# A change to a kernel

A Trainium2 kernel in raw Bass. Each change is traced through the code before it is run; then its result is given, and at the end why.

## The inputs

From the reference program:

~~~python
kernel_name = 'mk_decoder_preln_d1_seqx_r8_6490e1'
~~~

The reference program's inputs, by name, type and shape:

~~~text
x: float32 [16, 128, 256]
ctx_512: float32 [16, 128, 64]
L0_attn_Wr: float32 [256, 256]
L0_attn_br: float32 [256]
L0_attn_Wk: float32 [256, 256]
L0_attn_bk: float32 [256]
L0_attn_Wv: float32 [256, 256]
L0_attn_bv: float32 [256]
L0_attn_Wg: float32 [256, 256]
L0_attn_bg: float32 [256]
L0_attn_Wo: float32 [256, 256]
L0_attn_bo: float32 [256]
L0_attn_ln_g: float32 [256]
L0_attn_ln_b: float32 [256]
L0_attn_maa_k: float32 [256]
L0_attn_maa_v: float32 [256]
L0_attn_maa_r: float32 [256]
L0_attn_maa_g: float32 [256]
L0_attn_time_decay: float32 [32]
L0_attn_time_faaaa: float32 [32]
L0_xattn_Wq: float32 [256, 256]
L0_xattn_Wkv_expand: float32 [512, 64]
L0_xattn_Wout: float32 [256, 256]
L0_ffn_router_w: float32 [8, 256]
L0_ffn_w_gate: float32 [8, 256, 176]
L0_ffn_w_up: float32 [8, 256, 176]
L0_ffn_w_down: float32 [8, 176, 256]
L0_ffn_sw_gate: float32 [256, 704]
L0_ffn_sw_up: float32 [256, 704]
L0_ffn_sw_down: float32 [704, 256]
L0_ffn_shared_gate_w: float32 [256]
~~~

## The kernel

This version passes the check below. Parts that the changes do not touch are left out, as marked.

~~~python
from contextlib import ExitStack
import concourse.bass as bass
from concourse import mybir
F32 = mybir.dt.float32
F32R = mybir.dt.float32r
BF16 = mybir.dt.bfloat16
I32 = mybir.dt.int32
ALU = mybir.AluOpType
ACT = mybir.ActivationFunctionType
AX = mybir.AxisListType.X
P = 128
NEG = -1.0e30
def decoder_layer(nc, x, ctx_in, Wr, br, Wk, bk, Wv, bv, Wg, bg, Wo, bo, ln_g, ln_b,
                  maa_k, maa_v, maa_r, maa_g, time_decay, time_faaaa, Wq, Wkv, Wout,
                  router_w, w_gate, w_up, w_down, sw_gate, sw_up, sw_down, shared_gate_w, out):
    B, T, C = x.shape
    H = time_decay.shape[0]
    N = C // H
    L = ctx_in.shape[2]
    XH = 16
    XD = C // XH
    E, _, I = w_gate.shape
    SI = sw_gate.shape[1]
    KC = C // P
    GB = 4
    NG = B // GB
    GT = GB * T
    HT = GT // 2
    NR = E * I
    NF = NR + SI
    FB = -(-NF // P)
    FP = FB * P
    FN = 2 * FB
    TICKS = FN + 3
    LN_EPS = 1e-5
    GN_EPS = 1e-5 * 64
    assert T == P and KC == 2 and GT == 512 and N == 8 and XD == 16 and NF - (FB - 1) * P == 64
    es = ExitStack()
    with es:
        def sb(name, shape, dt):
            return es.enter_context(nc.sbuf_tensor(name, shape, dt))
        def sb_with_view(name, view, shape):
            at = -(-nc.sbuf_base // 32) * 32
            t = sb(name, shape, F32R)
            return t, nc.alloc_sbuf_tensor_at(view, shape, F32, offset=at)
        def sem(name):
            return es.enter_context(nc.semaphore(name))
# ... lines 48 to 64 left out
        bvB = sb("bvB", [P, C], F32)
        boB = sb("boB", [P, C], F32)
        cols = sb("cols", [P, 9, KC], F32)
        BR, BK, BG, LNG, LNB, MR, MK, MV, MG = range(9)
# ... lines 69 to 71 left out
        headsel = sb("headsel", [P, KC, P], F32)
# ... lines 73 to 78 left out
        CWS = 3
# ... lines 80 to 89 left out
        A = sb("A", [P, 10240], F32)
# ... lines 91 to 94 left out
        XX = A[:, 2048:3072].rearrange("p (k b t) -> p k b t", k=KC, b=GB)
        vt = tokx
        gact = A[:, 3072:4096].rearrange("p (k n) -> p k n", k=KC)
        VW = 4 * N
# ... lines 99 to 106 left out
        xvp = A[:, R2 + 2048:R2 + 4096].rearrange("p (b h n) -> p b h n", b=GB, h=XH)
        QT = GT // 2
        ysb = rT
        def y_part_of(e):
            return A[:, e * QT:(e + 1) * QT]
        cT = A[:, 1024:1024 + HT]
        gn_var = A[:, 1024 + GT:1024 + GT + P]
        gn_y = A[:, 1024 + GT + P:1024 + GT + 2 * P]
# ... lines 115 to 122 left out
        def score_base(g, b):
            return 4 * (b % 2) if g == 0 else 0
        def weights_of(g, b):
            return pex2 if g == 0 and b % 2 else pex
        def attend_bank(g, b):
            return score_base(g, b) if g == 0 else 4
        tok2 = A[:, 5120:6144].rearrange("p (b c) -> p b c", b=GB)
        S = sb("S", [P, 400], F32)
        taken = [0]
        def small(n, w):
            taken[0] += n * w
            return S[:, taken[0] - n * w:taken[0]].rearrange("p (n w) -> p n w", n=n)
# ... lines 135 to 149 left out
        b_mean = A[:, R2 + 3912:R2 + 3912 + H]
        cwD = nc.dram_tensor("cw_rows", (NG, E + 1, GT), F32, kind="Internal").ap()
        PSB = es.enter_context(nc.psum_tensor("bank", [P, 8, 512], F32))
        PS = [PSB[:, i, :] for i in range(8)]
# ... lines 154 to 156 left out
        bias_in = sem("bias_in")
# ... lines 158 to 166 left out
        head_step = sem("head_step")
# ... lines 168 to 208 left out
        y_normed = sem("y_normed")
# ... lines 210 to 213 left out
        vp_ready = sem("vp_ready")
        xvp_zero = sem("xvp_zero")
        kbd_ready = sem("kbd_ready")
        xvp_ready = sem("xvp_ready")
# ... lines 218 to 260 left out
        R_EXP = 14
        R_STEPS = 20
        GN_STEPS = 13
        HEADVAR_MADE = 2 + 1 + 3
        CONSTS = HEADVAR_MADE + 1 + 3 * GB + 2 + 2 + E + 9 + 3
        block = es.enter_context(nc.Block())
        sq = [Wr, Wk, Wv, Wg, Wo, Wq, Wout]
        W_V, W_O, W_Q, W_OUT, W_KV, W_RT = 2, 4, 5, 6, 7, 8
# ... lines 269 to 272 left out
        W_BANK = [0, 1, 5, 6, 7, 0, 1, 6, 7]
        W_SINCE = {W_Q: 0, W_OUT: 1, W_KV: 3, W_RT: W_O}
        W_EARLY = 4
        SCORE_BANKS = [0, 1, 2, 3, 5, 6, 7]
        def taken_by_act(n):
            return n + 1 if n < W_V else n
        wd = w_down.rearrange("e i h -> (e i) h")
        RB = NR // P
        SB = SI // P
        FW = [(wGh, wGl, rawG, 0), (wGh, wGl, rawG, 1), (wUh, wUl, rawU, 0), (wUh, wUl, rawU, 1)]
        FD = [(0, 6), (6, RB), (RB, RB + SB)]
        NFW = len(FW) + len(FD) + 1
        def split_part(n, pool_side):
            if n < 4:
                hi, lo, raw, k = FW[n]
                w = slice(FCUT, NF) if pool_side else slice(0, FCUT)
                return hi[:, k, w], lo[:, k, w], raw[:, k, w]
            if n < 7:
                j0, j1 = FD[n - 4]
                cut = j0 + 2 * (j1 - j0) // 3
                w = slice(cut, j1) if pool_side else slice(j0, cut)
                return wDh[:, w, :], wDl[:, w, :], rawD[:, w, :]
            return wDh[0:64, FB - 1, :], wDl[0:64, FB - 1, :], rawD[0:64, FB - 1, :]
        FCUT = 2 * NF // 3
        def split_hi(n):
            if n < 4:
                hi, lo, raw, k = FW[n]
                return hi[:, k, 0:NF], raw[:, k, 0:NF]
            if n < 7:
                j0, j1 = FD[n - 4]
                return wDh[:, j0:j1, :], rawD[:, j0:j1, :]
            return wDh[0:64, FB - 1, :], rawD[0:64, FB - 1, :]
        def expert_rows(j):
            cuts = sorted({j * P, min((j + 1) * P, NF)} | {n * I for n in range(1, E + 1) if j * P < n * I < (j + 1) * P})
            return [(a - j * P, b - j * P, min(a // I, E)) for a, b in zip(cuts, cuts[1:])]
        def cw_bank(g):
            return 6 if g + 1 < NG else 1
        CW_DMAS = [len(expert_rows(n % FB)) for n in range(FN)]
        def cwb_landed(g, n):
            c = g * FN + n
            return 16 * sum(CW_DMAS[m % FN] for m in range(c % CWS, c + 1, CWS))
        LAST_C = (NG - 1) * FN
        AHEAD = 10
        SILU_AHEAD = 8
        LAST_BANKS = [5, 6, 2, 3, 4]
        LAST_HB, LAST_HT, LAST_CW = 12, 6, 8
        hb_last = A[:, R2:R2 + LAST_HB * HT].rearrange("p (s n) -> p s n", s=LAST_HB)
        cwb_last = A[:, LAST_HT * 2 * HT:LAST_HT * 2 * HT + LAST_CW * HT].rearrange("p (s n) -> p s n", s=LAST_CW)
        def last_cwb_landed(n):
            return 16 * sum(CW_DMAS[m] for m in range(n % LAST_CW, n + 1, LAST_CW))
        POINTS = ["n0", "n1", "n2", "n3", "n4", "n5"] + [f"x{b}{p}" for b in range(GB) for p in "abc"] + ["y0", "r0", "r1", "r2", "r3"]
        COUNT = dict(n0=1, n1=2, n2=2, n3=2, n4=2, n5=1, y0=1, r0=2, r1=1, r2=1, r3=2)
# ... lines 325 to 328 left out
        def ticks_at(g, point):
            first = sum(COUNT[p] for p in POINTS[:POINTS.index(point)])
            return range(first, first + COUNT[point])
        SPLIT_AT_END = dict(act=("y0",) + tuple(f"x{b}b" for b in range(GB)), pool=("n2", "y0") + tuple(f"x{b}b" for b in range(GB)))
        def split_late(engine, g, n):
            return 1 <= n <= FN and not any(n - 1 == ticks_at(g, p)[-1] for p in SPLIT_AT_END[engine])
        HIGH_AT = dict(n1=(3, 4), n2=(5, 6, 7))
        LOW_AT = dict(n2=(0,), n5=(1, 2, 3), x0a=(4, 5), x2a=(6, 7))
        LOW_POOL_AT = dict(n5=(3,), x1c=(4,), x3c=(5, 6))
        @block.sync
        def _(sp):
            sp.dma_start(tokx, x[0:GB].rearrange("b t c -> t b c")).then_inc(x_in, 16)
            sp.dma_start(td, time_decay.partition_broadcast(P)).then_inc(decay_in, 16)
            for n, v in ((MR, maa_r), (MK, maa_k), (MV, maa_v), (MG, maa_g), (BR, br), (BK, bk), (BG, bg)):
                with nc.allow_non_contiguous_dma(reason="256 values"):
                    sp.dma_start(cols[:, n, :], v.rearrange("(k p) -> p k", p=P)).then_inc(row_in, 16)
            sp.dma_start(tf, time_faaaa.partition_broadcast(P)).then_inc(row_in, 16)
            sp.dma_start(bvB[:], bv.partition_broadcast(P)).then_inc(bias_in, 16)
            for d in range(2):
                sp.dma_start(kv_raw[:, :, d, :], Wkv.rearrange("(o p) l -> p o l", p=P)).then_inc(w_in[W_KV], 16)
            sp.wait_ge(rw_zero, 1)
            sp.dma_start(rw_raw[0:E, :], router_w).then_inc(w_in[W_RT], 16)
            sp.dma_start(rw_raw[E:E + 1, :], shared_gate_w.unsqueeze(0)).then_inc(w_in[W_RT], 16)
            for n, v in ((LNG, ln_g), (LNB, ln_b)):
                with nc.allow_non_contiguous_dma(reason="256 values"):
                    sp.dma_start(cols[:, n, :], v.rearrange("(k p) -> p k", p=P)).then_inc(edge_in, 16)
            sp.dma_start(boB[:], bo.partition_broadcast(P)).then_inc(edge_in, 16)
            for n in range(W_EARLY):
                sp.wait_ge(w_in[n], 16)
            for w, (raw, we, ws) in enumerate(((rawG, w_gate, sw_gate), (rawU, w_up, sw_up))):
# ... lines 359 to 362 left out
            for n, ((j0, j1), src) in enumerate(zip(FD, (wd, wd, sw_down))):
                s0 = (j0 - (RB if j0 >= RB else 0)) * P
                sp.dma_start(rawD[:, j0:j1, :], src[s0:s0 + (j1 - j0) * P, :].rearrange("(j p) c -> p j c", p=P)).then_inc(f_in[4 + n], 16)
            sp.dma_start(rawD[0:64, FB - 1, :], sw_down[SB * P:SI, :]).then_inc(f_in[7], 16)
            def ffn_tick(f, n):
                c = f * FN + n
                if n < FN:
                    if c >= CWS:
                        sp.wait_ge(h_scaled, c - CWS + 1)
                    for a, b, e in expert_rows(n % FB):
                        hs = slice((n // FB) * HT, (n // FB + 1) * HT)
                        sp.dma_start(cwb[a:b, c % CWS, :], cwD[f, e, hs].partition_broadcast(b - a)).then_inc(cwb_in[c % CWS], 16)
                for half, when in ((0, FB + 8), (1, TICKS - 1)):
                    if n == when:
# ... lines 377 to 379 left out
            def point(g, name):
                if g:
                    for n in ticks_at(g, name):
                        ffn_tick(g - 1, n)
# ... lines 384 to 404 left out
            for n in range(FN):
                if n >= LAST_CW:
                    sp.wait_ge(h_scaled, LAST_C + n - LAST_CW + 1)
                for a, b, e in expert_rows(n % FB):
                    hs = slice((n // FB) * HT, (n // FB + 1) * HT)
                    sp.dma_start(cwb_last[a:b, n % LAST_CW, :], cwD[NG - 1, e, hs].partition_broadcast(b - a)).then_inc(last_cwb_in[n % LAST_CW], 16)
                if n == FN - 1:
                    for half in range(2):
# ... lines 413 to 417 left out
        def _(pool):
            done = [0]
            def made(ins):
                done[0] += 1
                ins.then_inc(consts, 1)
                pool.wait_ge(consts, done[0])
# ... lines 424 to 429 left out
            pool.wait_ge(dist_made, 1)
            pool.tensor_scalar(dist, dist, 0.0, None, ALU.max).then_inc(dist_made, 1)
            made(pool.memset(mhalf[:], -0.5))
            made(pool.memset(headvar[:], 1.0 / N))
# ... lines 434 to 438 left out
            VPAD_MADE = done[0]
# ... lines 440 to 450 left out
            def layer_rstd(s, g):
                i = 0 if s == 0 else 1
                pool.wait_ge(ln_mean[s], g * 4 + 4)
                pool.tensor_scalar(ve[:, i, :], mv[:, i, :, 1], LN_EPS, None, ALU.add).then_inc(ln_var[s], 1)
                pool.wait_ge(ln_var[s], g + 1)
                pool.tensor_tensor(rstd[:, i, :], ve[:, i, :], mhalf[:], ALU.pow).then_inc(ln_rstd[s], 1)
            layer_rstd(0, 0)
            def zero_edge(g):
                if g:
                    pool.wait_ge(t_ready, g * 16)
                pool.memset(xnT[:, :, :, 0:1], 0.0).then_inc(edge_zero, 1)
            zero_edge(0)
            def receptance(g, u):
                m, b = u // 4, u % 4
                if b == 0:
                    pool.wait_ge(r_ready, g * 2 + m + 1)
                if u == 0:
                    pool.wait_ge(mask_cols, 1)
                    if g:
                        pool.wait_ge(xn_turned[2], g * 4)
                if u >= 2:
                    pool.wait_ge(s_ready, g * 32 + 4 * (u - 1))
                pool.tensor_tensor(rbd[:, u % 2, :, :], rT[:, m, b * T:(b + 1) * T].unsqueeze(1).to_broadcast([P, 4, T]),
                                   mcol[:].unsqueeze(2).to_broadcast([P, 4, T]), ALU.mult).then_inc(rbd_ready, 1)
            for b in range(GB):
                rows = headsel[32 * b:32 * b + 32]
# ... lines 477 to 485 left out
            def decay_cut_half(n):
                hs = slice(n * H // 2, (n + 1) * H // 2)
                pool.wait_ge(decay_exp, n + 1)
                pool.affine_select(out=decay[:, hs, :], in_=decay[:, hs, :], compare_op=ALU.is_gt, fill=0.0, base=0,
                                   pattern=[[0, H // 2], [1, P]], channel_multiplier=-1).then_inc(decay_cut, 1)
            def diagonal(n):
                hs = slice(H // 2 + n * H // 4, H // 2 + (n + 1) * H // 4)
                pool.wait_ge(decay_cut, 2)
                pool.wait_ge(bonus_made, n + 1)
                pool.tensor_tensor(decay[:, hs, :], decay[:, hs, :], bonus[:, n * H // 4:(n + 1) * H // 4, :], ALU.add).then_inc(decay_high, 1)
            decay_cut_half(0)
            receptance(0, 0)
# ... lines 498 to 501 left out
            def low_part(f, n):
                c = f * FN + n
                pool.wait_ge(h_hi, c + 1)
                pool.tensor_tensor(hT[:, c % 2, 1, :], hb[:, c % 2, :], hT[:, c % 2, 0, :].bitcast(F32),
                                   ALU.subtract).then_inc(h_lo, 1)
            def ffn_tick(f, n):
                if split_late("pool", f + 1, n):
                    low_part(f, n - 1)
                if n < FN:
                    c = f * FN + n
                    pool.wait_ge(gu_used, c + 1)
                    pool.wait_ge(cwb_in[c % CWS], cwb_landed(f, n))
                    pool.tensor_tensor(hb[:, c % 2, :], hb[:, c % 2, :], cwb[:, c % CWS, :], ALU.mult).then_inc(h_scaled, 1)
            def split_low(n):
                pool.wait_ge(f_hi, n + 1)
                hi, lo, raw = split_part(n, True)
                pool.tensor_tensor(lo, raw, hi.bitcast(F32), ALU.subtract).then_inc(f_lo[1], 1)
            def point(g, name):
                if g:
                    for n in ticks_at(g, name):
                        ffn_tick(g - 1, n)
                    if name in SPLIT_AT_END["pool"]:
                        low_part(g - 1, n)
                else:
                    for n in LOW_POOL_AT.get(name, ()):
                        if name == "n5":
                            pool.wait_ge(xn_ready[1], GB)
                        split_low(n)
            for g in range(NG):
# ... lines 531 to 540 left out
                pool.wait_ge(xres_in, g * 16 + 16)
                pool.tensor_tensor(res[:, g % 2], res[:, g % 2], boB[:].unsqueeze(1).to_broadcast([P, GB, C]), ALU.add).then_inc(xbo_ready, 1)
                point(g, "n0")
                pool.wait_ge(y_part, g * 8 + 8)
                for w in range(2):
                    other = slice(XD, 2 * XD) if w == 0 else slice(0, XD)
                    pool.memset(xvp.rearrange("p b (h w) n -> p (b h) w n", w=2)[:, :, w, other], 0.0).then_inc(xvp_zero, 1)
                if g == 0:
                    pool.wait_ge(w_tp, 9)
                    pool.wait_ge(xvp_zero, 2)
                    for t in (wDh, wDl):
                        pool.memset(t[64:P, FB - 1, :].bitcast(F32), 0.0).then_inc(pads, 1)
# ... lines 553 to 581 left out
            def scale_last(n):
                h = hb_last[:, n % LAST_HB, :]
                pool.wait_ge(gu_used, LAST_C + n + 1)
                pool.wait_ge(last_cwb_in[n % LAST_CW], last_cwb_landed(n))
                pool.tensor_tensor(h, h, cwb_last[:, n % LAST_CW, :], ALU.mult).then_inc(h_scaled, 1)
            scale_last(0)
            scale_last(1)
            for n in range(FN):
# ... lines 590 to 592 left out
                pool.tensor_tensor(hT_last[:, n % LAST_HT, 1, :], hb_last[:, n % LAST_HB, :],
                                   hT_last[:, n % LAST_HT, 0, :].bitcast(F32), ALU.subtract).then_inc(h_lo, 1)
        @block.scalar
        def _(act):
# ... lines 597 to 600 left out
            def take_weight(n, dst):
                act.wait_ge(w_tp, n + 1)
                act.activation(dst, PS[W_BANK[n]][:, :].rearrange("p (i o) -> p i o", i=KC), ACT.Copy).then_inc(w_taken, 1)
# ... lines 604 to 606 left out
            def mixed_input(g):
                act.wait_ge(xn_turned[0], g * 4 + 4)
                act.wait_ge(edge_zero, g + 1)
                act.activation(xnT[:, 0, :, 1:T + 1], PS[2][:, :].rearrange("p (b t) -> p b t", b=GB), ACT.Copy).then_inc(xnT_act, 1)
            def take_rk(g, key):
                if g == 0 and not key:
                    act.wait_ge(row_in, 16 * 8)
                for m in range(2) if not key else ():
                    act.wait_ge(proj_done, g * 8 + m + 1)
                    act.activation(rT[:, m, :], PS[4 if m == 0 else 2][:, :], ACT.Identity, bias=cols[:, BR, m:m + 1]).then_inc(r_ready, 1)
                for m in range(2) if key else ():
                    act.wait_ge(proj_done, g * 8 + 2 + m + 1)
                    act.activation(kT[:, m, :], PS[3 + m][:, :], ACT.Identity, bias=cols[:, BK, m:m + 1]).then_inc(k_ready, 1)
            def take_g(g):
                for m in range(2):
                    act.wait_ge(proj_done, g * 8 + 6 + m + 1)
                    act.activation(gact[:, m, :], PS[4 if m == 0 else 2][:, :], ACT.Silu, bias=cols[:, BG, m:m + 1]).then_inc(g_ready, 1)
            def pad_v(g, u):
                half, b = u // 4, u % 4
                if u == 0:
                    act.wait_ge(v_ready, g * 2 + 2)
                    if g == 0:
                        act.wait_ge(consts, HEADVAR_MADE + 1)
                if u >= 2:
                    act.wait_ge(y_part, g * 8 + u - 1)
                act.activation(vpad[:, u % 2, :].rearrange("p (h n) -> p h n", n=VW)[:, :, 0:N],
                               vt[:, b, half * P:(half + 1) * P].rearrange("p (h n) -> p h n", n=N), ACT.Copy).then_inc(vpad_ready, 1)
            def take_y(g, e):
                act.wait_ge(y_part, g * 8 + 2 * (e + 1))
                if e:
                    act.wait_ge(var_done, g * 4 + e)
                act.activation(y_part_of(e), PS[4][:, 0:QT], ACT.Copy).then_inc(y_copied, 1)
                act.activation(y_sq, PS[4][:, 0:QT], ACT.Square).then_inc(y_squared, 1)
            def high_part(f, n):
                c = f * FN + n
                act.wait_ge(h_scaled, c + 1)
                if c >= 2:
                    act.wait_ge(down_done, c - 1)
                act.activation(hT[:, c % 2, 0, :], hb[:, c % 2, :], ACT.Copy).then_inc(h_hi, 1)
            def ffn_tick(f, n):
                if split_late("act", f + 1, n):
                    high_part(f, n - 1)
                if n < FN:
                    c = f * FN + n
                    act.wait_ge(gu_ready, c + 1)
                    if c >= 2:
                        act.wait_ge(h_lo, c - 1)
                    act.activation(hb[:, c % 2, :], PS[5 + c % 2][:, 0:HT], ACT.Silu).then_inc(silu_done, 1)
            def silu_last(n):
                act.wait_ge(gu_ready, LAST_C + n + 1)
                if n >= LAST_HB:
                    act.wait_ge(h_lo, LAST_C + n - LAST_HB + 1)
                act.activation(hb_last[:, n % LAST_HB, :], PS[LAST_BANKS[n % 5]][:, 0:HT], ACT.Silu).then_inc(silu_done, 1)
            def split_high(n):
                act.wait_ge(f_in[n], 32 if n < 4 else 16)
                if n == 4:
                    act.wait_ge(w_tp, 9)
                hi, raw = split_hi(n)
                act.activation(hi, raw, ACT.Copy).then_inc(f_hi, 1)
            def point(g, name):
                if g:
                    for n in ticks_at(g, name):
                        ffn_tick(g - 1, n)
                    if name in SPLIT_AT_END["act"]:
                        if name[0] == "x":
                            act.activation(spare, mhalf[:, 0:1], ACT.Exp).then_inc(exp_table, 1)
                        high_part(g - 1, n)
                else:
                    for n in HIGH_AT.get(name, ()):
                        split_high(n)
            def decay_powers(n):
                if n == 0:
                    act.wait_ge(td_neg, 1)
                    act.wait_ge(dist_made, 2)
                for h in range(n * H // 2, (n + 1) * H // 2):
                    last = act.activation(decay[:, h, :], dist, ACT.Exp, scale=td[:, h:h + 1])
                last.then_inc(decay_exp, 1)
            def bonus_half(n):
                if n == 0:
                    act.wait_ge(row_in, 16 * 8)
                for h in range(n * H // 4, (n + 1) * H // 4):
                    last = act.activation(bonus[:, h, :], ident[:], ACT.Copy, scale=tf[:, H // 2 + h:H // 2 + h + 1])
                last.then_inc(bonus_made, 1)
# ... lines 690 to 738 left out
                def take_maxima(b):
                    act.wait_ge(nm_turned, g * 4 + b + 1)
                    act.activation(nmT[:], PS[score_base(g, b)].bitcast(BF16)[:, 0:P], ACT.Copy).then_inc(nmT_ready, 1)
                def exponentials(b, banks):
                    for i in banks:
                        act.wait_ge(t_ready, g * 16 + 4 * b + i + 1)
                        if i == 0 and b and g:
                            act.wait_ge(o_part, g * 4 + b)
                        elif i == 0 and b >= 2:
                            act.wait_ge(o_part, g * 4 + b - 1)
                        act.activation(weights_of(g, b)[:, i, :], PS[score_base(g, b) + i][:, :], ACT.Exp).then_inc(p_exp, 1)
# ... lines 750 to 800 left out
        def _(pe):
            mm = nc.tensor.matmul
            def turn_weight(n):
# ... lines 804 to 819 left out
                last.then_inc(w_tp, 1)
            def turn_norm(s, g, src, bank):
                for b in range(GB):
                    pe.wait_ge(xn_ready[s], g * 4 + b + 1)
                    for k in range(KC):
                        last = nc.tensor.transpose(PS[bank + k][:, b * T:(b + 1) * T], src[:, b, k * P:(k + 1) * P], ident[:])
                    last.then_inc(xn_turned[s], 1)
            def idle_product(n, bank, early=False):
                for _ in range(n):
                    if early:
                        mm(PS[bank][:, 0:P], ident[:], ident[:], start=True, stop=True)
                    else:
                        mm(PS[bank][:, :], identb[:], identb[:].unsqueeze(1).to_broadcast([P, 4, P]), start=True, stop=True)
            RING = [4, 2, 3]
# ... lines 834 to 856 left out
            def three(out_ap, wh, wl, xh, xl, start, stop, skip=False):
                mm(out_ap, wh, xh, start=start, stop=False, skip_group_check=skip)
                mm(out_ap, wh, xl, start=False, stop=False, skip_group_check=skip)
                return mm(out_ap, wl, xh, start=False, stop=stop, skip_group_check=skip)
# ... lines 861 to 894 left out
            def ffn_tick(f, n):
                if n < FN:
                    gate_up(f, n)
                if 2 <= n < FN + 2:
                    down(f, n - 2)
            def point(g, name):
                if g:
                    for n in ticks_at(g, name):
                        ffn_tick(g - 1, n)
# ... lines 904 to 919 left out
            for g in range(NG):
                def scores(u):
# ... lines 922 to 930 left out
                    for i in range(4):
# ... lines 932 to 940 left out
                        rows = slice(32 * i, 32 * i + 32)
                        mm(PS[SCORE_BANKS[n % 7]][:, :], kT[rows, m, t], rbd[rows, u % 2, :, :], start=True, stop=True).then_inc(s_ready, 1)
                def mixed(u):
                    b, e = u % 4, u // 2
                    if u % 2 == 0 and e:
                        pe.wait_ge(y_squared, g * 4 + e)
                    pe.wait_ge(vpad_ready, g * 8 + u + 1)
                    pe.wait_ge(pt_ready, g * 32 + 4 * u + 4)
                    for j in range(4):
                        for i in range(4):
                            a = (4 * i + j) * VW - j * N
                            last = mm(PS[4][32 * i:32 * i + 32, (b % 2) * T:(b % 2 + 1) * T], vpad[:, u % 2, a:a + VW],
                                      att[:, (u % 2) * 4 + i, j * T:(j + 1) * T], start=j == 0, stop=j == 3, skip_group_check=True)
                    last.then_inc(y_part, 1)
                def variance(e):
                    m, pair = e // 2, e % 2
                    pe.wait_ge(y_squared, g * 4 + e + 1)
                    for q in range(2):
                        b = 2 * pair + q
                        last = mm(PS[4][32 * b:32 * b + 32, (2 + m) * P:(3 + m) * P], headvar[:, m, :], y_sq[:, q * T:(q + 1) * T],
                                  start=True, stop=True, skip_group_check=True)
                    last.then_inc(var_done, 1)
# ... lines 963 to 982 left out
                           skip_group_check=True).then_inc(kp_ready, 1)
                for q in range(2):
                    for e in range(2):
                        rows = slice(L * e, L * e + L)
                        last = mm(PS[3 if e == 0 else 0][:, q * C:(q + 1) * C], cT[rows, q * T:(q + 1) * T], wK[rows, C:2 * C],
                                  start=q == 0, stop=True, skip_group_check=True)
                        if q == 1:
                            last.then_inc(vp_ready, 1)
                point(g, "n1")
                if g == 0:
                    pe.wait_ge(consts, CONSTS)
                    idle_product(10, 7)
                pe.wait_ge(kbd_ready, g * 4 + 4)
                pe.wait_ge(xvp_ready, g * 4 + 4)
                pe.wait_ge(gn_step, g * GN_STEPS + GN_STEPS)
                for m in range(2):
                    for b in range(GB):
                        rows = slice(32 * b, 32 * b + 32)
                        last = mm(PS[b][:, m * P:(m + 1) * P], headsel[rows, m, :], gn_y[rows, :], start=True, stop=True,
                                  skip_group_check=True)
                    last.then_inc(rstd_spread, 1)
                point(g, "n2")
                if g == 0:
                    idle_product(6, 7)
                def out_projection(src, ready, w, banks, done):
                    for q in range(2):
                        for k in range(KC):
                            if q == 0:
                                pe.wait_ge(*ready[k])
                            for b in range(2):
                                t = slice((2 * q + b) * T, (2 * q + b + 1) * T)
                                last = mm(PS[banks[q]][:, b * C:(b + 1) * C], src[:, k, t], w[:, k, :], start=k == 0 and b == 0,
                                          stop=k == 1, skip_group_check=True)
                        last.then_inc(done, 1)
                out_projection(gact, [(y_gated, g * 2 + 1), (y_gated, g * 2 + 2)], wO, (4, 0), wo_ready)
                if g == 0:
                    idle_product(22, 7)
                point(g, "n3")
                point(g, "n4")
                turn_norm(1, g, tok1, 1)
                point(g, "n5")
                pe.wait_ge(xT1_act, g + 1)
# ... lines 1025 to 1051 left out
                def turn_maxima(b):
                    pe.wait_ge(nm_ready, g * 4 + b + 1)
                    nc.tensor.transpose(PS[score_base(g, b)].bitcast(BF16)[:, 0:P], nm2[:].rearrange("p r z h -> p (r z h)"),
                                        identb[:]).then_inc(nm_turned, 1)
# ... lines 1056 to 1157 left out
        def _(dve):
            tt, ts, stt = nc.vector.tensor_tensor, nc.vector.tensor_scalar, nc.vector.scalar_tensor_tensor
            def pair(bank):
                return bank[:, :].rearrange("p (b c) -> p b c", b=2)
            def half_stats(s, src, q):
                i = 0 if s == 0 else 1
                for b in (2 * q, 2 * q + 1):
                    nc.vector.bn_stats(st[:, i, b, :], src[:, b, :]).then_inc(ln_stats[s], 1)
            def half_means(s, g, q):
                i = 0 if s == 0 else 1
                dve.wait_ge(ln_stats[s], g * 4 + 2 * q + 2)
                for b in (2 * q, 2 * q + 1):
                    nc.vector.bn_aggr(mv[:, i, b, :], st[:, i, b, :]).then_inc(ln_mean[s], 1)
            def layer_stats(s, g, src):
                i = 0 if s == 0 else 1
                for b in range(GB):
                    nc.vector.bn_stats(st[:, i, b, :], src[:, b, :]).then_inc(ln_stats[s], 1)
                dve.wait_ge(ln_stats[s], g * 4 + GB)
                for b in range(GB):
                    nc.vector.bn_aggr(mv[:, i, b, :], st[:, i, b, :]).then_inc(ln_mean[s], 1)
            def layer_apply(s, g, src, dst):
                i = 0 if s == 0 else 1
                dve.wait_ge(ln_rstd[s], g + 1)
                for b in range(GB):
                    ts(dst[:, b, :], src[:, b, :], mv[:, i, b, 0:1], rstd[:, i, b:b + 1], ALU.subtract, ALU.mult).then_inc(xn_ready[s], 1)
            nc.vector.memset(rw_raw, 0.0).then_inc(rw_zero, 1)
            dve.wait_ge(consts, HEADVAR_MADE)
            nc.vector.tensor_reduce(mcol[:], headvar[:, 0, 0:P // N].rearrange("p (q j) -> p j q", j=4), AX, ALU.add).then_inc(head_step, 1)
            dve.wait_ge(head_step, 1)
            ts(mcol[:], mcol[:], float(N), None, ALU.mult).then_inc(mask_cols, 1)
            dve.wait_ge(mask_cols, 1)
            nc.vector.tensor_reduce(xcol[:], mcol[:].rearrange("p (w j) -> p w j", w=2), AX, ALU.add).then_inc(mask_cols, 1)
            dve.wait_ge(td_exp, 1)
            ts(td, td, 1.0e30, -1.0, ALU.min, ALU.mult).then_inc(td_neg, 1)
            dve.wait_ge(x_in, 16)
            layer_stats(0, 0, tokx)
            layer_apply(0, 0, tokx, tokx)
            def input_differences(g):
                dve.wait_ge(xn_turned[0], g * 4 + 4)
                dve.wait_ge(edge_zero, g + 1)
                nc.vector.tensor_copy(xnT[:, 1, :, 1:T + 1], PS[3][:, :].rearrange("p (b t) -> p b t", b=GB)).then_inc(xnT_dve, 1)
                dve.wait_ge(xnT_act, g + 1)
                tt(XX[:, 0], xnT[:, 0, :, 0:T], xnT[:, 0, :, 1:T + 1], ALU.subtract).then_inc(xx_ready, 1)
                dve.wait_ge(xnT_dve, g + 1)
                tt(XX[:, 1], xnT[:, 1, :, 0:T], xnT[:, 1, :, 1:T + 1], ALU.subtract).then_inc(xx_ready, 1)
            def mixed_input(g, c):
                i, k = c // 2, c % 2
                if c < 2:
                    dve.wait_ge(xx_ready, g * 2 + c + 1)
                if c >= 4:
                    dve.wait_ge(proj_done, g * 8 + 2 * (i - 2) + 2)
                stt(xm[:, c % 4, :].rearrange("p (b t) -> p b t", b=GB), XX[:, k], cols[:, MR + i, k:k + 1],
                    xnT[:, k, :, 1:T + 1], ALU.mult, ALU.add).then_inc(xm_ready, 1)
            def take_v(g):
                for q in range(2):
                    dve.wait_ge(proj_done, g * 8 + 4 + q + 1)
                    if q == 0:
                        dve.wait_ge(xm_ready, g * 8 + 8)
                        if g == 0:
                            dve.wait_ge(head_step, 6)
                    tt(vt[:, 2 * q:2 * q + 2, :], pair(PS[2 if q == 0 else 3]), bvB[:].unsqueeze(1).to_broadcast([P, 2, C]),
                       ALU.add).then_inc(v_ready, 1)
            input_differences(0)
            dve.wait_ge(row_in, 16 * 8)
            for c in range(4):
                mixed_input(0, c)
            dve.wait_ge(w_tp, W_V + 1)
            by_head = PS[W_BANK[W_V]][:, :].rearrange("p (k h n) -> p k h n", k=KC, n=N)
            nc.vector.tensor_reduce(v_sum, by_head, AX, ALU.add).then_inc(head_step, 1)
            dve.wait_ge(head_step, 2)
            ts(v_mean, v_sum, 1.0 / N, None, ALU.mult).then_inc(head_step, 1)
            dve.wait_ge(head_step, 3)
            for k in range(KC):
                ins = tt(wA[:, 2, k, :].rearrange("p (h n) -> p h n", n=N), by_head[:, k],
                         v_mean[:, k, :].unsqueeze(2).to_broadcast([P, H, N]), ALU.subtract)
            ins.then_inc(v_centred, 1)
            mixed_input(0, 4)
            mixed_input(0, 5)
            dve.wait_ge(bias_in, 16)
            bv_head = bvB[:].rearrange("p (h n) -> p h n", n=N)
            nc.vector.tensor_reduce(b_mean, bv_head, AX, ALU.add).then_inc(head_step, 1)
            dve.wait_ge(head_step, 4)
            ts(b_mean, b_mean, 1.0 / N, None, ALU.mult).then_inc(head_step, 1)
            dve.wait_ge(head_step, 5)
            tt(bv_head, bv_head, b_mean.unsqueeze(2).to_broadcast([P, H, N]), ALU.subtract).then_inc(head_step, 1)
            mixed_input(0, 6)
            mixed_input(0, 7)
            take_v(0)
            dve.wait_ge(decay_cut, 1)
            for h in range(H // 2):
                stt(decay[:, h, :], ident[:], tf[:, h:h + 1], decay[:, h, :], ALU.mult, ALU.add).then_inc(decay_low, 1)
            def ffn_tick(f, n):
                if n - 3 in (FB - 1, FN - 1):
                    half = (n - 3) // FB
                    dve.wait_ge(down_done, f * FN + (half + 1) * FB)
                    r = res[:, f % 2, 2 * half:2 * half + 2, :]
                    tt(r, pair(PS[7]), r, ALU.add).then_inc(x3_ready, 1)
                if n < FN:
                    c = f * FN + n
                    dve.wait_ge(silu_done, c + 1)
                    tt(hb[:, c % 2, :], hb[:, c % 2, :], PS[5 + c % 2][:, HT:GT], ALU.mult).then_inc(gu_used, 1)
            def point(g, name):
                if g:
                    for n in ticks_at(g, name):
                        ffn_tick(g - 1, n)
                else:
                    for n in LOW_AT.get(name, ()):
                        dve.wait_ge(f_hi, n + 1)
                        hi, lo, raw = split_part(n, False)
                        tt(lo, raw, hi.bitcast(F32), ALU.subtract).then_inc(f_lo[0], 1)
            for g in range(NG):
                X = res[:, g % 2]
                def weigh(u, i):
                    first = 16 * (u // 4) + 4 * i
                    if g == 0 and i == 0 and u % 4 == 0:
                        dve.wait_ge(*((decay_low, H // 2) if u == 0 else (decay_high, 2)))
                    if u == 1 and i == 2 and g:
                        dve.wait_ge(cw_out, 16 * g)
                    dve.wait_ge(s_ready, g * 32 + 4 * u + i + 1)
                    if u >= 2 and i == 0:
                        dve.wait_ge(y_part, g * 8 + u - 1)
                    tt(att[:, (u % 2) * 4 + i, :].rearrange("p (j t) -> p j t", j=4),
                       PS[SCORE_BANKS[(4 * u + i) % 7]][:, :].rearrange("p (j t) -> p j t", j=4),
                       decay[:, first:first + 4, :], ALU.mult).then_inc(pt_ready, 1)
                for u in range(8):
                    for i in range(4):
                        weigh(u, i)
                def norm_step(n):
                    if n == 0:
                        dve.wait_ge(var_done, g * 4 + 4)
                        dve.wait_ge(s_ready, g * 32 + 32)
                        ins = ts(gn_var, PS[4][:, 2 * P:3 * P], GN_EPS, None, ALU.add)
                    else:
                        dve.wait_ge(gn_step, g * GN_STEPS + n)
                        n -= 1
                        if n == 0:
                            ins = tt(gn_var, PS[4][:, 3 * P:4 * P], gn_var, ALU.add)
                        elif n == 1:
                            ins = ts(gn_y.bitcast(I32), gn_var.bitcast(I32), 1, None, ALU.logical_shift_right)
                        elif n == 2:
                            ins = ts(gn_y.bitcast(I32), gn_y.bitcast(I32), -1.0, float(0x5F3759DF), ALU.mult, ALU.add)
                        elif n % 3 == 0:
                            ins = stt(gn_t, gn_y, -0.5, gn_var, ALU.mult, ALU.mult)
                        elif n % 3 == 1:
                            ins = tt(gn_t, gn_t, gn_y, ALU.mult)
                        else:
                            ins = stt(gn_y, gn_t, 1.5, gn_y, ALU.add, ALU.mult)
                    ins.then_inc(gn_step, 1)
                point(g, "n0")
                for n in range(GN_STEPS):
                    norm_step(n)
                dve.wait_ge(xvp_zero, g * 2 + 2)
                for e in range(2):
                    dve.wait_ge(vp_ready, g * 2 + e + 1)
                    for w in range(2):
                        src = PS[3 if e == 0 else 0][:, :].rearrange("p (b h w d) -> p b h w d", b=2, w=2, d=XD)
                        dst = xvp[:, e:GB:2].rearrange("p b (h w) n -> p b h w n", w=2)
                        nc.vector.tensor_copy(dst[:, :, :, w, XD * w:XD * w + XD], src[:, :, :, w, :]).then_inc(xvp_ready, 1)
                point(g, "n1")
                dve.wait_ge(y_copied, g * 4 + 4)
                if g == 0:
                    dve.wait_ge(edge_in, 48)
                for m in range(2):
                    dve.wait_ge(rstd_spread, g * 2 + 2)
                    y3 = ysb[:, m, :].rearrange("p (b t) -> p b t", b=GB)
                    stt(y3, y3, cols[:, LNG, m:m + 1], PSB[:, 0:GB, m * P:(m + 1) * P], ALU.mult, ALU.mult).then_inc(y_normed, 1)
                for m in range(2):
                    dve.wait_ge(y_normed, g * 2 + m + 1)
                    stt(gact[:, m, :], ysb[:, m, :], cols[:, LNB, m:m + 1], gact[:, m, :], ALU.add, ALU.mult).then_inc(y_gated, 1)
                point(g, "n2")
                dve.wait_ge(xbo_ready, g + 1)
                for q in range(2):
                    dve.wait_ge(wo_ready, g * 2 + q + 1)
                    tt(X[:, 2 * q:2 * q + 2, :], pair(PS[4 if q == 0 else 0]), X[:, 2 * q:2 * q + 2, :], ALU.add).then_inc(x1_ready, 1)
                    dve.wait_ge(x1_ready, g * 2 + q + 1)
                    half_stats(1, X, q)
                    half_means(1, g, q)
                point(g, "n3")
                layer_apply(1, g, X, tok1)
                point(g, "n4")
                dve.wait_ge(xn_turned[1], g * 4 + 4)
                nc.vector.tensor_copy(xT1[:, 1, :], PS[2][:, :]).then_inc(xT1_dve, 1)
                point(g, "n5")
                def maxima(b):
# ... lines 1342 to 1344 left out
                    nc.vector.tensor_reduce(nm[:].rearrange("p (i h) -> p i h", i=4), PSB[:, score_base(g, b):score_base(g, b) + 4, :].rearrange("p i (h t) -> p i h t", h=4),
                                            AX, ALU.max, negate=True).then_inc(max_ready, 1)
                    dve.wait_ge(max_ready, g * 4 + b + 1)
                    if g or b:
                        dve.wait_ge(nm_turned, g * 4 + b)
                    nm4 = nm[:].unsqueeze(1).to_broadcast([P, 4, XH])
                    nc.vector.tensor_copy(nm2[:, :, 0, :], nm4).then_inc(nm_hi, 1)
                    dve.wait_ge(nm_hi, g * 4 + b + 1)
                    tt(nm2[:, :, 1, :], nm4, nm2[:, :, 0, :], ALU.subtract).then_inc(nm_ready, 1)
                def attended(b):
                    dve.wait_ge(o_part, g * 4 + b + 1)
                    if b:
                        dve.wait_ge(yT_ready, g * 4 + b)
                    nc.vector.reciprocal(rec, PS[attend_bank(g, b)][:, 2 * P:4 * P]).then_inc(rec_ready, 1)
                    dve.wait_ge(rec_ready, g * 4 + b + 1)
                    tt(yT[:, :, b * T:(b + 1) * T], PS[attend_bank(g, b)][:, 0:2 * P].rearrange("p (m t) -> p m t", m=KC),
                       rec.rearrange("p (m t) -> p m t", m=KC), ALU.mult).then_inc(yT_ready, 1)
                if g == 0:
                    maxima(0)
# ... lines 1364 to 1390 left out
                for q in range(2):
                    dve.wait_ge(wout_ready, g * 2 + q + 1)
                    tt(X[:, 2 * q:2 * q + 2, :], pair(PS[q]), X[:, 2 * q:2 * q + 2, :], ALU.add).then_inc(x2_ready, 1)
                    dve.wait_ge(x2_ready, g * 2 + q + 1)
                    half_stats(2, X, q)
# ... lines 1396 to 1407 left out
                for k in range(2):
                    dve.wait_ge(xTf_hi, g * 2 + k + 1)
                    tt(xTf[:, 1, k, :], PS[k][:, :], xTf[:, 0, k, :].bitcast(F32), ALU.subtract).then_inc(xTf_lo, 1)
                point(g, "r2")
                point(g, "r3")
# ... lines 1413 to 1416 left out
                def step(ins):
                    steps[0] += 1
                    ins.then_inc(r_step, 1)
                    dve.wait_ge(r_step, g * R_STEPS + steps[0])
                def over(a, n):
                    return a.unsqueeze(2).to_broadcast([P, GB, n])
# ... lines 1423 to 1446 left out
                assert steps[0] == R_STEPS, steps[0]
                nc.vector.tensor_copy(cw[:, :, E:E + 1], r_w[:, :, 1:2]).then_inc(cw_ready, 1)
            def product_last(n):
                dve.wait_ge(silu_done, LAST_C + n + 1)
                h = hb_last[:, n % LAST_HB, :]
                tt(h, h, PS[LAST_BANKS[n % 5]][:, HT:GT], ALU.mult).then_inc(gu_used, 1)
            def residual_last(half):
                dve.wait_ge(down_done, LAST_C + (half + 1) * FB)
                r = res[:, (NG - 1) % 2, 2 * half:2 * half + 2, :]
                tt(r, pair(PS[7]), r, ALU.add).then_inc(x3_ready, 1)
            for n in range(FN):
                product_last(n)
# ... lines 1459 to 1462 left out
INPUTS = ['x', 'ctx_512', 'L0_attn_Wr', 'L0_attn_br', 'L0_attn_Wk', 'L0_attn_bk', 'L0_attn_Wv', 'L0_attn_bv', 'L0_attn_Wg',
# ... lines 1464 to 1467 left out
def kernel(**inputs):
# ... lines 1469 to 1473 left out
    for name in INPUTS:
        a = np.ascontiguousarray(inputs[name])
        arrays[f"in_{name}"] = a
        args.append(nc.dram_tensor(f"in_{name}", a.shape, mybir.dt.from_np(a.dtype), kind="ExternalInput").ap())
    shape = inputs['x'].shape
    args.append(nc.dram_tensor("out_x", shape, F32, kind="ExternalOutput").ap())
# ... lines 1480 to 1483 left out
~~~

## The check

Each version is built for the chip and then run in the instruction-level simulator with its race detector on. The run must end, and the outputs must be finite and agree with the reference within bounds. A version can fail by a data race, a semaphore race, a deadlock, NaN or inf, wrong values, a read of memory that it has not written, or a refusal by the build. The simulator fills memory that was never written with NaN and refuses most reads of bytes that still belong to an earlier tile. The race detector takes semaphore waits and drains, with what follows from them, as order. Queue order serves between TensorE's matmuls and transposes, except in the row-tile case below; on another engine it does not order a compute instruction's write after an earlier compute instruction's read, whatever the distance. It also counts as data races, when nothing orders them, two engines on one PSUM bank and 32-partition quadrant, reads included; two matmuls from different row tiles of one tiling mode into one bank and quadrant; and two Pool instructions in which different Q7 cores both read or both write the same 16 partitions, the cores being counted from each operand's start partition. A wait on an engine's compute instruction covers its earlier compute instructions. Most reads of SBUF or PSUM bytes last written under another tensor's name are refused, padding included.

## Change 1, to the kernel above

~~~diff
--- before.py
+++ after.py
@@ -339,11 +339,11 @@
         def _(sp):
             sp.dma_start(tokx, x[0:GB].rearrange("b t c -> t b c")).then_inc(x_in, 16)
             sp.dma_start(td, time_decay.partition_broadcast(P)).then_inc(decay_in, 16)
+            sp.dma_start(bvB[:], bv.partition_broadcast(P)).then_inc(bias_in, 16)
             for n, v in ((MR, maa_r), (MK, maa_k), (MV, maa_v), (MG, maa_g), (BR, br), (BK, bk), (BG, bg)):
                 with nc.allow_non_contiguous_dma(reason="256 values"):
                     sp.dma_start(cols[:, n, :], v.rearrange("(k p) -> p k", p=P)).then_inc(row_in, 16)
             sp.dma_start(tf, time_faaaa.partition_broadcast(P)).then_inc(row_in, 16)
-            sp.dma_start(bvB[:], bv.partition_broadcast(P)).then_inc(bias_in, 16)
             for d in range(2):
                 sp.dma_start(kv_raw[:, :, d, :], Wkv.rearrange("(o p) l -> p o l", p=P)).then_inc(w_in[W_KV], 16)
             sp.wait_ge(rw_zero, 1)
@@ -992,23 +992,28 @@
                 if g == 0:
                     pe.wait_ge(consts, CONSTS)
                     idle_product(10, 7)
-                pe.wait_ge(kbd_ready, g * 4 + 4)
-                pe.wait_ge(xvp_ready, g * 4 + 4)
+                if g:
+                    pe.wait_ge(kbd_ready, g * 4 + 4)
+                    pe.wait_ge(xvp_ready, g * 4 + 4)
                 pe.wait_ge(gn_step, g * GN_STEPS + GN_STEPS)
+                spread = 0 if g else 4
                 for m in range(2):
                     for b in range(GB):
                         rows = slice(32 * b, 32 * b + 32)
-                        last = mm(PS[b][:, m * P:(m + 1) * P], headsel[rows, m, :], gn_y[rows, :], start=True, stop=True,
+                        last = mm(PS[spread + b][:, m * P:(m + 1) * P], headsel[rows, m, :], gn_y[rows, :], start=True, stop=True,
                                   skip_group_check=True)
                     last.then_inc(rstd_spread, 1)
                 point(g, "n2")
                 if g == 0:
-                    idle_product(6, 7)
+                    pe.wait_ge(kbd_ready, 4)
+                    idle_product(6, 1)
                 def out_projection(src, ready, w, banks, done):
                     for q in range(2):
                         for k in range(KC):
                             if q == 0:
                                 pe.wait_ge(*ready[k])
+                            elif g == 0 and src is gact and k == 0:
+                                pe.wait_ge(xvp_ready, 4)
                             for b in range(2):
                                 t = slice((2 * q + b) * T, (2 * q + b + 1) * T)
                                 last = mm(PS[banks[q]][:, b * C:(b + 1) * C], src[:, k, t], w[:, k, :], start=k == 0 and b == 0,
@@ -1191,7 +1196,14 @@
             ts(td, td, 1.0e30, -1.0, ALU.min, ALU.mult).then_inc(td_neg, 1)
             dve.wait_ge(x_in, 16)
             layer_stats(0, 0, tokx)
+            dve.wait_ge(bias_in, 16)
+            bv_head = bvB[:].rearrange("p (h n) -> p h n", n=N)
+            nc.vector.tensor_reduce(b_mean, bv_head, AX, ALU.add).then_inc(head_step, 1)
+            dve.wait_ge(head_step, 2)
+            ts(b_mean, b_mean, 1.0 / N, None, ALU.mult).then_inc(head_step, 1)
             layer_apply(0, 0, tokx, tokx)
+            dve.wait_ge(head_step, 3)
+            tt(bv_head, bv_head, b_mean.unsqueeze(2).to_broadcast([P, H, N]), ALU.subtract).then_inc(head_step, 1)
             def input_differences(g):
                 dve.wait_ge(xn_turned[0], g * 4 + 4)
                 dve.wait_ge(edge_zero, g + 1)
@@ -1214,7 +1226,7 @@
                     if q == 0:
                         dve.wait_ge(xm_ready, g * 8 + 8)
                         if g == 0:
-                            dve.wait_ge(head_step, 6)
+                            dve.wait_ge(head_step, 4)
                     tt(vt[:, 2 * q:2 * q + 2, :], pair(PS[2 if q == 0 else 3]), bvB[:].unsqueeze(1).to_broadcast([P, 2, C]),
                        ALU.add).then_inc(v_ready, 1)
             input_differences(0)
@@ -1224,22 +1236,15 @@
             dve.wait_ge(w_tp, W_V + 1)
             by_head = PS[W_BANK[W_V]][:, :].rearrange("p (k h n) -> p k h n", k=KC, n=N)
             nc.vector.tensor_reduce(v_sum, by_head, AX, ALU.add).then_inc(head_step, 1)
-            dve.wait_ge(head_step, 2)
+            dve.wait_ge(head_step, 5)
             ts(v_mean, v_sum, 1.0 / N, None, ALU.mult).then_inc(head_step, 1)
-            dve.wait_ge(head_step, 3)
+            dve.wait_ge(head_step, 6)
             for k in range(KC):
                 ins = tt(wA[:, 2, k, :].rearrange("p (h n) -> p h n", n=N), by_head[:, k],
                          v_mean[:, k, :].unsqueeze(2).to_broadcast([P, H, N]), ALU.subtract)
             ins.then_inc(v_centred, 1)
             mixed_input(0, 4)
             mixed_input(0, 5)
-            dve.wait_ge(bias_in, 16)
-            bv_head = bvB[:].rearrange("p (h n) -> p h n", n=N)
-            nc.vector.tensor_reduce(b_mean, bv_head, AX, ALU.add).then_inc(head_step, 1)
-            dve.wait_ge(head_step, 4)
-            ts(b_mean, b_mean, 1.0 / N, None, ALU.mult).then_inc(head_step, 1)
-            dve.wait_ge(head_step, 5)
-            tt(bv_head, bv_head, b_mean.unsqueeze(2).to_broadcast([P, H, N]), ALU.subtract).then_inc(head_step, 1)
             mixed_input(0, 6)
             mixed_input(0, 7)
             take_v(0)
@@ -1306,13 +1311,16 @@
                 point(g, "n0")
                 for n in range(GN_STEPS):
                     norm_step(n)
-                dve.wait_ge(xvp_zero, g * 2 + 2)
-                for e in range(2):
-                    dve.wait_ge(vp_ready, g * 2 + e + 1)
-                    for w in range(2):
-                        src = PS[3 if e == 0 else 0][:, :].rearrange("p (b h w d) -> p b h w d", b=2, w=2, d=XD)
-                        dst = xvp[:, e:GB:2].rearrange("p b (h w) n -> p b h w n", w=2)
-                        nc.vector.tensor_copy(dst[:, :, :, w, XD * w:XD * w + XD], src[:, :, :, w, :]).then_inc(xvp_ready, 1)
+                def take_values():
+                    dve.wait_ge(xvp_zero, g * 2 + 2)
+                    for e in range(2):
+                        dve.wait_ge(vp_ready, g * 2 + e + 1)
+                        for w in range(2):
+                            src = PS[3 if e == 0 else 0][:, :].rearrange("p (b h w d) -> p b h w d", b=2, w=2, d=XD)
+                            dst = xvp[:, e:GB:2].rearrange("p b (h w) n -> p b h w n", w=2)
+                            nc.vector.tensor_copy(dst[:, :, :, w, XD * w:XD * w + XD], src[:, :, :, w, :]).then_inc(xvp_ready, 1)
+                if g:
+                    take_values()
                 point(g, "n1")
                 dve.wait_ge(y_copied, g * 4 + 4)
                 if g == 0:
@@ -1320,10 +1328,12 @@
                 for m in range(2):
                     dve.wait_ge(rstd_spread, g * 2 + 2)
                     y3 = ysb[:, m, :].rearrange("p (b t) -> p b t", b=GB)
-                    stt(y3, y3, cols[:, LNG, m:m + 1], PSB[:, 0:GB, m * P:(m + 1) * P], ALU.mult, ALU.mult).then_inc(y_normed, 1)
+                    stt(y3, y3, cols[:, LNG, m:m + 1], PSB[:, 0 if g else 4:GB if g else 8, m * P:(m + 1) * P], ALU.mult, ALU.mult).then_inc(y_normed, 1)
                 for m in range(2):
                     dve.wait_ge(y_normed, g * 2 + m + 1)
                     stt(gact[:, m, :], ysb[:, m, :], cols[:, LNB, m:m + 1], gact[:, m, :], ALU.add, ALU.mult).then_inc(y_gated, 1)
+                if g == 0:
+                    take_values()
                 point(g, "n2")
                 dve.wait_ge(xbo_ready, g + 1)
                 for q in range(2):
~~~

### Trace

1. The hunks, in order.
 - Sync: the `bvB` load (`bias_in`) moves ahead of the `row_in` loads.
 - PE, after `point(g, "n1")`: at g = 0 the waits on `kbd_ready` and `xvp_ready` leave this place. The rstd spread goes to banks 4..7 instead of 0..3. `idle_product(6, 7)` becomes a `kbd_ready` wait plus `idle_product(6, 1)`. `out_projection` gains a wait on `xvp_ready` 4 before q = 1, k = 0.
 - DVE start: the `b_mean` block moves up around `layer_apply(0, 0, ...)`, and the `head_step` numbers change.
 - DVE `take_v`: waits `head_step` 4 instead of 6.
 - DVE weight-V centring: waits 5 and 6, and the old bias block is gone.
 - DVE group loop: the copy into `xvp` becomes `take_values()`, run at g = 0 after `y_gated`. The `y_normed` operand reads banks 4..7 at g = 0.

2. Does `head_step` still count right? The increments run mcol reduce 1, `b_mean` reduce 2, `b_mean` scale 3, `bv_head` subtract 4, `v_sum` reduce 5, `v_mean` scale 6.
 - Wait 2 precedes the scale, wait 3 the subtract, wait 5 the `v_mean` scale, wait 6 the loop over `wA`. Each wait names the direct producer.
 - `take_v(0)` needs the subtract, which is increment 4. The total stays 6 and every visible increment is DVE's, so no foreign increment can meet a wait.

3. Is `bvB` loaded before its new early read? `dve.wait_ge(bias_in, 16)` stands before the reduce, and the load has `bias_in` alone with one increment of 16.
 - Can the load be stuck? Sync issues it third, with no wait in front, so no cycle forms with `rw_zero`, which DVE increments earlier still.
 - `row_in` still totals 8 loads, and its waits are for 16 * 8.

4. Do the bytes of `b_mean`, `A[:, R2 + 3912:R2 + 3912 + H]`, hold something live that early? They lie in `xvp`, `A[:, R2 + 2048:R2 + 4096]`. Pool first zeroes that after `y_part` 8, far later.
 - Formerly the write came after `w_tp` 3 and `proj_done` 2. An early tenant retired by those would now be hit. The views that might be such tenants (raw weights, `v_sum`, `v_mean`) are in left-out lines, so this stays a residual doubt. No printed view shows an early tenant.
 - Within the block, the in-place scale and subtract each follow a wait. `layer_apply` between them touches `tokx`, `mv` and `rstd`.

5. Is bank 4 free when the spread writes columns 0:128 and 128:256 at g = 0? Those columns held y, read by ACT in `take_y` (`y_copied`, then `y_squared`).
 - PE waits `gn_step` 13. The first norm step waits `var_done` 4, and `variance(3)` waits `y_squared` 4, which covers the earlier `y_copied` instruction. Both ACT reads are done.
 - The variance columns 256:512 are read by norm steps 0 and 1, also covered by 13. Clearing the bank's written bits harms nothing, because no group there is open.

6. Are banks 5, 6 and 7 free? The last score tiles there are read by DVE in `weigh`, all before `norm_step(0)`, so `gn_step` 13 covers them.
 - W_KV and W_RT used banks 6 and 7. Score tiles n = 5 and n = 6 reuse those banks. The lines of `turn_weight` and part of `scores` are left out, but `W_SINCE` ties those turns to weights 3 and 4 rather than to scores. `idle_product(10, 7)` also writes bank 7 just before.
 - Row tiles: `headsel[rows]` with b = 0..3 puts row tile b into bank 4 + b only. The scores, from other 32-row tiles, are separated by PE completion, the DVE read and `gn_step`. The idle product contracts over all 128 rows, a different tiling mode. The check names only different row tiles of one mode.

7. Does DVE read the right banks? `PSB[:, 0 if g else 4:GB if g else 8, ...]` parses as 4:8 at g = 0 and 0:4 at g = 1, the same shape [P, 4, 128]. Output and first input are SBUF, so the one tensor from PSUM is legal.
 - The `rstd_spread` wait for 2 covers both m.

8. What overwrites banks 4..7 afterwards? `out_projection` q = 0 writes bank 4 after `y_gated` 1. DVE issues both `y_normed` instructions before the first `y_gated`, so the wait covers both PSUM reads.
 - Between the spread and that wait PE writes only bank 1. The old `idle_product(6, 7)` would have destroyed the rstd of b = 3; the diff moved it. `idle_product(22, 7)` follows `out_projection`, hence follows `y_gated` 2.

9. Is bank 1 free for the idle product? The key projection's bank is in left-out lines. The earlier version wrote banks 0..3 only after `kbd_ready` and `xvp_ready`. Value projection banks are 3 and 0, so whatever held bank 1 is covered by `pe.wait_ge(kbd_ready, 4)`, kept directly before the product. `turn_norm(1, ...)` later writes 1 and 2 in PE order.
 - Could a key reader share banks 4..7 with the spread? PE issues that projection before waiting on `gn_step`, while bank 4 is still read by DVE, and 5..7 serve the FFN at g = 1. That points to 1 and 2.

10. Are banks 0 and 3 kept until `take_values()` at g = 0? The spread no longer touches them. `out_projection` q = 0 writes bank 4. q = 1 writes bank 0, but at k = 0 it takes the `elif` branch: `g == 0 and src is gact and k == 0` gives the wait for `xvp_ready` 4, two e times two w. Bank 3 has no writer before that wait.
 - For the later projection, the wait has by then passed.

11. Can this deadlock? PE waits `y_gated` 1 and 2, then `xvp_ready` 4. DVE after `y_gated` waits `xvp_zero` 2, which Pool gives after `y_part` 8, then `vp_ready` 1 and 2, incremented by PE before the spread. DVE then waits `wo_ready` 1, from q = 0, which needs no `xvp_ready`. No cycle.
 - At the `kbd_ready` wait PE has already given `rstd_spread`. It had to reach the same value before in the old order.

12. Does anything lose order through the later `xvp_ready`? `wo_ready` 1 no longer implies it, but its visible waiter is DVE, whose add behind it reads bank 4 and writes `X`, and touches neither `xvp` nor banks 0 and 3. `wo_ready` 2 implies both. The copies write `xvp`, already zeroed under `xvp_zero` 2. Attend reads it behind `out_projection` on PE, after the wait. For g = 1, all code paths are as before.

13. Weighing. The riskiest access on the printed lines is the spread into bank 4, closed by `gn_step` 13 through `var_done` and `y_squared`. The next is bank 7, closed by moving the idle product and by `y_gated`. What remains is the early `b_mean` write into a region of `A` with unseen tenants; a fault there would be a data race. The semaphore renumbering and bank moves are consistent, so the forecast is a pass.

Verdict before the run: it passes the check (chance of passing: 81 in 100).

### Result

The version passed the check.

## Why change 1 passed

A near version failed with a data race:

~~~text
PsumBankConflict: PSUM bank conflict (core 0): PE WRITE(bank) and the earlier Activation READ(bank) both use PSUM bank 1, partitions 0-31, and nothing orders them: the earlier instruction is Activation instruction #95 and engine PE is only synchronized with Activation instructions through #91.
Prior Instruction I-1703 : ACT Activation out=[dt.float32@A_set+7680:[[10240, 128], [128, 2], [256, 2], [1, 128]]] in=[dt.float32@bank_set+768:[[4096, 128], [512, 2], [1, 256]], 0, dt.float32@xcol_set+1:[[2, 128], [1, 1]], 0] func=ActivationFunctionType.Copy  update:S[kbd_ready]++1
[cut]
~~~

From that version to this one:

~~~diff
--- before.py
+++ after.py
@@ -1006,6 +1006,6 @@
                 point(g, "n2")
                 if g == 0:
-                    pe.wait_ge(y_normed, 2)
-                    idle_product(6, 7)
+                    pe.wait_ge(kbd_ready, 4)
+                    idle_product(6, 1)
                 def out_projection(src, ready, w, banks, done):
                     for q in range(2):
~~~

Moving the group-0 rstd spread to banks 4 to 7 removes the wait on `kbd_ready` before it. PE must still not write bank 1 until Activation has read the keys there. The line that keeps this is `pe.wait_ge(kbd_ready, 4)`, directly before `idle_product(6, 1)`.

The near version had `pe.wait_ge(y_normed, 2)` and `idle_product(6, 7)` there. Its message gives the read: `bank_set+768` with a 512 step over 2 is columns 256 to 511 of banks 1 and 2, and the instruction ends in `S[kbd_ready]++1`. It is Activation #95, while PE was synchronized only through #91. The `y_normed` and `y_gated` waits did not reach it. The message does not name the PE write. With the idle product on bank 7, it is likely a transpose of `turn_norm(1, g, tok1, 1)`, the next printed PE write to bank 1.

The kernel before the change waited for `kbd_ready` at `g * 4 + 4` ahead of a spread into banks 0 to 3, which covered every later write. The rule, from the check and the message, is that two engines on one bank and quadrant need an order. The Trainium skill says such a collision raises an error on trn2, reads against a PE write included.

Bank 7 is safe because the idle product left it. Banks 0 and 3 wait on `xvp_ready` 4.

The trace in hindsight. The forecast was right. Step 9 decided it: it tied bank 1 to the kept `kbd_ready` wait and inferred that the keys use banks 1 and 2. That rested on left-out lines, and the message's offset 768 and step 512 bear it out. Step 13 ranked bank 4 as the riskiest access, though the near version failed on bank 1. 

The pass settles for the checker step 4's doubt about unseen early tenants under `b_mean`, and step 6's about the left-out `turn_weight` and `scores` lines. It settles nothing about the chip.

To carry over. When a PE write moves to other PSUM banks and its waits go with it, list every later PE write to the old banks and find the wait that still covers each engine's last read there.
